# A change to a kernel

A Trainium2 kernel in raw Bass. Each change is traced through the code before it is run; then its result is given, and at the end why.

## The inputs

The reference program's inputs, by name, type and shape:

~~~text
x: float32 [6250, 256]
src: int32 [200000]
dst: int32 [200000]
edge_weight: float32 [200000]
L0_gnn_weight: float32 [256, 256]
L0_gnn_bias: float32 [256]
L0_mix_Wq: float32 [256, 256]
L0_mix_bq: float32 [256]
L0_mix_Wk: float32 [256, 256]
L0_mix_bk: float32 [256]
L0_mix_Wv: float32 [256, 256]
L0_mix_bv: float32 [256]
L0_mix_Wo: float32 [256, 256]
L0_mix_bo: float32 [256]
L0_mix_W1: float32 [256, 1024]
L0_mix_b1: float32 [1024]
L0_mix_W2: float32 [1024, 256]
L0_mix_b2: float32 [256]
L0_mix_ln1_g: float32 [256]
L0_mix_ln1_b: float32 [256]
L0_mix_ln2_g: float32 [256]
L0_mix_ln2_b: float32 [256]
L0_ffn_gamma: float32 [256]
L0_ffn_beta: float32 [256]
L0_ffn_Wr: float32 [256, 8]
L0_ffn_br: float32 [8]
L0_ffn_W1: float32 [8, 256, 512]
L0_ffn_b1: float32 [8, 512]
L0_ffn_W2: float32 [8, 512, 256]
L0_ffn_b2: float32 [8, 256]
~~~

## The kernel

This version passes the check below. Parts that the changes do not touch are left out, as marked.

~~~python
import concourse.bass as bass
from concourse import mybir
from contextlib import ExitStack
F32 = mybir.dt.float32
F32R = mybir.dt.float32r
I32 = mybir.dt.int32
U32 = mybir.dt.uint32
ALU = mybir.AluOpType
ACT = mybir.ActivationFunctionType
ds = bass.ds
P = 128
N = 6250
NE = 200000
D = 256
KC = D // P
NH = 8
DH = D // NH
FF = 1024
FC = FF // P
E = 8
H = 512
HC = H // P
EPS = 1e-5
NB = -(-N // P)
LASTN = N - (NB - 1) * P
GB = 4
FULL = NB // GB
assert NB == FULL * GB + 1
EC = -(-NE // P)
TAILE = NE - (P - 1) * EC
SH = 8
SCAT_STEPS = -(-EC // (2 * SH))
ECP = SCAT_STEPS * 2 * SH
GT = 4
GS = GT * P
NG = (P * EC + GS * NB) // GS
HALF_G = 2
GATHER_STEPS = -(-NG // (2 * HALF_G))
NG = GATHER_STEPS * 2 * HALF_G
NT = NG * GT
HT = HALF_G * GT
CARRY = 2 * HALF_G
ZERO_DMAS = 16
STATB = 7
assert NB % STATB == 0
def wait(eng, sem, value, passed=None):
    eng.wait_ge(sem, value)
def wait_apart(eng, sem, value, passed):
    eng.wait_ge(sem, value)
    eng.sem_inc(passed, 1)
class Chain:
    def __init__(self, eng, sem, passed=None):
        self.eng, self.sem, self.base, self.off, self.k, self.passed = eng, sem, 0, 0, 0, passed
    def __call__(self, ins, apart=False):
        self.k += 1
        ins.then_inc(self.sem, 1)
        (wait_apart if apart else wait)(self.eng, self.sem, self.off + (self.base + self.k), self.passed)
    def turn(self, i, per):
        self.base, self.off, self.k = self.base + self.k, i * per, 0
    def end_turn(self, per):
        assert self.k == per, (self.k, per)
    def after(self, turns, per):
        self.base, self.off, self.k = self.base + turns * per, 0, 0
def over_groups(eng, chain, per, body):
    if chain is not None:
        chain.turn(0, 0)
    with eng.Fori(0, FULL) as g:
        if chain is not None:
            chain.off, chain.k = g * per, 0
        body(g, GB)
        if chain is not None:
            chain.end_turn(per)
    if chain is not None:
        chain.after(FULL, per)
    body(FULL, 1)
LO_CREDIT, GELU_CREDIT, DOWN_CREDIT, READ_CREDIT = 2, 1, 2 * GB, GB
PREPARE_SEQ = 4 + 2 + 3 + 4 + 4
def over_pairs(eng, chain, per, body):
    assert FULL % 2 == 0
    if chain is not None:
        chain.turn(0, 0)
    with eng.Fori(0, FULL // 2 - 1) as i:
        if chain is not None:
            chain.off, chain.k = i * per, 0
        over_pairs.turn = i
        for k in range(2):
            body(i * 2 + k, k, GB, GB)
        if chain is not None:
            chain.end_turn(per)
    if chain is not None:
        chain.after(FULL // 2 - 1, per)
    body(FULL - 2, 0, GB, GB)
    body(FULL - 1, 1, GB, 1)
    body(FULL, 0, 1, 0)
def program(nc, x, src, dst, edge_weight, gnn_w, gnn_b, Wq, bq, Wk, bk, Wv, bv, Wo, bo,
            W1, b1, W2, b2, ln1_g, ln1_b, ln2_g, ln2_b, gamma, beta, Wr, br, eW1, eb1, eW2, eb2, out):
    support = nc.dram_tensor("support", (NB * P, D), F32).ap()
    slots = nc.dram_tensor("slots", (P * NT + (ECP - EC) * P, 4), F32).ap()
    xnb = nc.dram_tensor("xnb", (NB * P, D), F32).ap()
    resid = nc.dram_tensor("resid", (NB * P, D), F32).ap()
    agg = nc.dram_tensor("agg", ((NB + NG) * P, D), F32).ap()
    ctx = ExitStack()
    with ctx:
        def sem(name):
            return ctx.enter_context(nc.semaphore(name))
        def alloc(stack, name, shape, dt=F32):
            return stack.enter_context(nc.sbuf_tensor(name, shape, dt))
        ident = alloc(ctx, "ident", [P, P])
        iota_row = alloc(ctx, "iota_row", [P, P])
        ones = alloc(ctx, "ones", [P, P])
        eps_col = alloc(ctx, "eps_col", [P, 1])
        ps = [ctx.enter_context(nc.psum_tensor(f"ps{i}", [P, 512], F32)) for i in range(8)]
        early = ExitStack()
        R = alloc(early, "R", [P, NB, D])
        mv = alloc(early, "mv", [P, NB, 2])
        rstd = alloc(early, "rstd", [P, NB])
        rec = alloc(early, "rec", [P, ECP, 4])
        pos_i = alloc(early, "pos_i", [P, ECP], I32)
        cnt = alloc(early, "cnt", [P, NB])
        base = alloc(early, "base", [P, NB])
# ... lines 121 to 125 left out
        iota_g = alloc(early, "iota_g", [P, NG])
        keep = alloc(early, "keep", [P, NG])
        dest_f = alloc(early, "dest_f", [P, NG])
        dest_i = alloc(early, "dest_i", [P, NG], I32)
# ... lines 130 to 132 left out
        st_rec = [alloc(early, f"st_rec{h}", [P, SH, 4]) for h in range(2)]
        st_pos = [alloc(early, f"st_pos{h}", [P, SH], I32) for h in range(2)]
        st_tab = [alloc(early, f"st_tab{h}", [P, HT, 4]) for h in range(2)]
        big = alloc(early, "big", [P, 2, HT, D])
        rows = [big[:, h, :, :] for h in range(2)]
        uT = big[:, :, :, :].rearrange("p h t d -> p (h t d)").rearrange("p (f t) -> p f t", f=FC)
        mid = alloc(early, "mid", [P, 2, HT * P])
        hot = [mid[:, h, :].rearrange("p (t n) -> p t n", t=HT) for h in range(2)]
        xn = mid[:, 0, :].rearrange("p (t d) -> p t d", t=GB)
        xnT = mid[:, 1, :].rearrange("p (c t) -> p c t", c=KC)
        carry = alloc(early, "carry", [P, CARRY, D])
        wg_sb = alloc(early, "wg_sb", [P, KC, D])
        wkv_sb = alloc(early, "wkv_sb", [P, KC, 2 * D])
# ... lines 146 to 159 left out
        ksum = alloc(early, "ksum", [P, KC])
        ksel = alloc(early, "ksel", [P, KC, P])
        stats = alloc(early, "stats", [P, STATB, 6])
        smv = alloc(early, "smv", [P, STATB, 2])
        gmv = alloc(early, "gmv", [P, GB, 2])
        grs = alloc(early, "grs", [P, GB])
        edge = ExitStack()
        hi = alloc(edge, "hi", [P, EC])
        ea = alloc(edge, "ea", [P, EC])
        eb = alloc(edge, "eb", [P, EC])
        ec = alloc(edge, "ec", [P, EC])
        gflags = ea[:, 0:3 * NG].rearrange("p (k g) -> p k g", k=3)
        edge.close()
        qneg = alloc(early, "qneg", [P, KC, GB * P])
        qphi = alloc(early, "qphi", [P, KC, GB * P])
        attnT = alloc(early, "attnT", [P, KC, GB * P])
        h1 = alloc(early, "h1", [P, GB, D])
        tmp = alloc(early, "tmp", [P, GB, D])
# ... lines 178 to 211 left out
        consts = sem("consts")
# ... lines 213 to 225 left out
        flags_summed = sem("flags_summed")
        pos_done = sem("pos_done")
        dest_done = sem("dest_done")
# ... lines 229 to 266 left out
        mix_done = sem("mix_done")
        tab_in = [sem(f"tab_in{h}") for h in range(2)]
        gathered = [sem(f"gathered{h}") for h in range(2)]
        hot_done = [sem(f"hot_done{h}") for h in range(2)]
        summed = [sem(f"summed{h}") for h in range(2)]
        carried = sem("carried")
        agg_stored = [sem(f"agg_stored{c}") for c in range(CARRY)]
        xnb_ready = sem("xnb_ready")
        xnb_stored = sem("xnb_stored")
        resid_stored = sem("resid_stored")
        late_in = sem("late_in")
        stage_in = [sem(f"stage_in{k}") for k in range(2)]
        whi_done = sem("whi_done")
# ... lines 280 to 302 left out
        MIXW_DMAS = 18
        LATE_DMAS = 6
        block = ctx.enter_context(nc.Block())
        @block.sync
        def _(sp):
# ... lines 308 to 319 left out
                sp.dma_start(row_b[:, n, :], a.partition_broadcast(P)).then_inc(mixw_in, 16)
            sp.dma_start(bkv_b[:, 0:D], bk.partition_broadcast(P)).then_inc(mixw_in, 16)
            sp.dma_start(bkv_b[:, D:2 * D], bv.partition_broadcast(P)).then_inc(mixw_in, 16)
            with nc.allow_non_contiguous_dma(reason="bias columns, a few kilobytes"):
                sp.dma_start(bq_col[:, :], bq.rearrange("(c p) -> p c", p=P)).then_inc(mixw_in, 16)
                sp.dma_start(b1_col[:, :], b1.rearrange("(c p) -> p c", p=P)).then_inc(mixw_in, 16)
            sp.wait_ge(pos_done, 1)
            def stage(it, h):
                col = it * (2 * SH) + h * SH
                sp.dma_start(st_rec[h][:, :, :], rec[:, ds(col, SH), :]).then_inc(staged[h], 16)
                sp.dma_start(st_pos[h][:, :], pos_i[:, ds(col, SH)]).then_inc(staged[h], 16)
            for h in range(2):
                stage(0, h)
            with sp.Fori(1, SCAT_STEPS) as it:
                for h in range(2):
                    sp.wait_ge(scattered[h], it * (16 * SH))
                    stage(it, h)
            for h in range(2):
                sp.wait_ge(scattered[h], SCAT_STEPS * 16 * SH)
            table = slots[0:P * NT, :].rearrange("(p t) c -> p t c", p=P)
            def load_slots(it, h):
                sp.dma_start(st_tab[h][:, :, :], table[:, ds(it * (2 * HT) + h * HT, HT), :]).then_inc(tab_in[h], 16)
            for h in range(2):
                load_slots(0, h)
            with sp.Fori(1, GATHER_STEPS) as it:
                for h in range(2):
                    sp.wait_ge(gathered[h], it * (16 * HT))
                    sp.wait_ge(hot_done[h], it)
                    load_slots(it, h)
            sp.wait_ge(carried, NG)
            for h in range(2):
                sp.wait_ge(gathered[h], GATHER_STEPS * 16 * HT)
            for c in range(CARRY):
                sp.wait_ge(agg_stored[c], NG // CARRY * 16)
            sp.wait_ge(resid_stored, 16 * (FULL + 1))
            sp.wait_ge(xnb_stored, 16 * (FULL + 1))
            for n, a in enumerate((gamma, beta)):
                sp.dma_start(lrow_b[:, n, :], a.partition_broadcast(P)).then_inc(late_in, 16)
            sp.dma_start(br_b[:, :], br.partition_broadcast(P)).then_inc(late_in, 16)
            sp.dma_start(eb2_sb[:, :], eb2).then_inc(late_in, 16)
# ... lines 360 to 364 left out
                    sp.wait_ge(wlo_done, 2 * (e - 1) + 1)
                sp.dma_start(work[:, 2 * (e % 2), :].rearrange("p (c n) -> p c n", c=KC),
                             eW1[e, :, :].rearrange("(c p) n -> p c n", p=P)).then_inc(stage_in[e % 2], 16)
                sp.dma_start(work[:, 2 * (e % 2) + 1, :].rearrange("p (c n) -> p c n", c=HC),
                             eW2[e, :, :].rearrange("(c p) n -> p c n", p=P)).then_inc(stage_in[e % 2], 16)
            sp.wait_ge(wlo_done, 2 * E + 1)
            def store_group(g, k, nb):
                sp.wait_ge(down_read, g * (E * GB) + (E * nb + READ_CREDIT))
                if nb == GB:
                    sp.dma_start(out[ds(g * (GB * P), GB * P), :].rearrange("(t p) d -> p t d", p=P),
                                 y[k]).then_inc(out_stored[k], 16)
                else:
                    sp.dma_start(out[g * (GB * P):N, :], y[k][0:LASTN, 0, :]).then_inc(out_stored[k], 16)
            def load_group(n, k, nb, before):
                row = n * (GB * P)
                if before:
                    sp.wait_ge(zt_done, n * KC)
                for to, a in ((ag, agg), (xb, xnb)):
                    sp.dma_start(to[:, 0:nb, :], a[ds(row, nb * P), :].rearrange("(t p) d -> p t d", p=P)).then_inc(group_in[k], 16)
                if before == 2:
                    sp.wait_ge(out_stored[k], (n // 2 if isinstance(n, int) else before_pairs[0]) * 16)
                sp.dma_start(y[k][:, 0:nb, :], resid[ds(row, nb * P), :].rearrange("(t p) d -> p t d", p=P)).then_inc(group_in[k], 16)
            before_pairs = [0]
            load_group(0, 0, GB, 0)
# ... lines 389 to 398 left out
            store_group(FULL, 0, 1)
            sp.wait_ge(out_stored[0], 16 * (FULL // 2 + 1))
            sp.wait_ge(out_stored[1], 16 * (FULL // 2))
        @block.gpsimd
        def _(pool):
# ... lines 404 to 410 left out
                                   pattern=[[1, P]], channel_multiplier=-1))
            bv3 = blockones[:, :].rearrange("p (h d) -> p h d", d=DH)
            seq(pool.affine_select(out=bv3, in_=ones[:, :].rearrange("p (h d) -> p h d", d=DH), compare_op=ALU.is_ge,
                                   fill=0.0, base=0, pattern=[[-DH, P // DH], [0, DH]], channel_multiplier=1))
            pool.affine_select(out=bv3, in_=bv3, compare_op=ALU.is_ge, fill=0.0, base=DH - 1,
                               pattern=[[DH, P // DH], [0, DH]], channel_multiplier=-1).then_inc(consts, 1)
            if ECP > EC:
                pool.iota(pos_i[:, EC:ECP], [[P, ECP - EC]], base=P * NT, channel_multiplier=1).then_inc(consts, 1)
            pool.wait_ge(slots_zero, 16 * ZERO_DMAS)
            with pool.Fori(0, SCAT_STEPS) as it:
                for h in range(2):
                    wait_apart(pool, staged[h], it * 32 + 32, pool_passed)
                    for j in range(SH):
                        pool.indirect_dma_start(
                            out=slots, out_offset=bass.IndirectOffsetOnAxis(ap=st_pos[h][:, j:j + 1], axis=0),
                            in_=st_rec[h][:, j, :], in_offset=None).then_inc(scattered[h], 16)
            pool.wait_ge(sup_stored, 16 * (FULL + 1))
            def gather(it, h):
                wait_apart(pool, tab_in[h], it * 16 + 16, pool_passed)
                for j in range(HT):
                    pool.indirect_dma_start(
                        out=rows[h][:, j, :], out_offset=None, in_=support,
                        in_offset=bass.IndirectOffsetOnAxis(ap=st_tab[h][:, j, 0:1].bitcast(I32), axis=0)
                    ).then_inc(gathered[h], 16)
            pool.wait_ge(mix_done, FULL + 1)
            for h in range(2):
                gather(0, h)
            with pool.Fori(1, GATHER_STEPS) as it:
                for h in range(2):
                    pool.wait_ge(summed[h], it * HALF_G)
                    gather(it, h)
        @block.tensor
        def _(pe):
            pe.wait_ge(consts, 1)
            pe.wait_ge(counts_done, 1)
            pe.matmul(ps[6][:, 0:NB], lhsT=tri[:, :], rhs=cnt[:, :], start=True, stop=True)
            pe.matmul(ps[6][:, 64:64 + NB], lhsT=ones[:, :], rhs=cnt[:, :], start=True, stop=True)
            pe.matmul(ps[6][0:NB, 128:129], lhsT=cnt[:, :], rhs=ones[:, 0:1], start=True, stop=True).then_inc(sums_ready, 1)
            pe.wait_ge(gb_done, 1)
            pe.matmul(ps[5][0:NB, 0:1], lhsT=tri[0:NB, 0:NB], rhs=gcol[0:NB, 0:1], start=True, stop=True).then_inc(sg_ready, 1)
            pe.wait_ge(flags_done, 1)
            for k, bank in enumerate((6, 7, 5)):
                last = pe.matmul(ps[bank][:, 0:NG], lhsT=ones[0:NB, :], rhs=gflags[0:NB, k, :], start=True, stop=True)
            last.then_inc(flags_summed, 1)
            pe.wait_ge(dest_done, 1)
            def transposes(nb, source, banks, done):
                for c in range(KC):
                    for j in range(nb):
                        last = pe.transpose(ps[banks[c]][:, j * P:(j + 1) * P], source[:, j, c * P:(c + 1) * P], ident[:, :])
                last.then_inc(done, 1)
# ... lines 461 to 467 left out
                def products(j):
                    if j >= 2:
                        pe.wait_ge(kv_read, g * GB + (j - 1))
                        pe.wait_ge(sup_read, g * GB + (j - 1))
                    for c in range(KC):
                        last = pe.matmul(ps[2 + j % 2][:, :], lhsT=xnT[:, c, j * P:(j + 1) * P], rhs=wkv_sb[:, c, :],
                                         start=(c == 0), stop=(c == KC - 1))
                    last.then_inc(kv_done, 1)
                    for c in range(KC):
                        last = pe.matmul(ps[4 + j % 2 * 2][:, 0:D], lhsT=xnT[:, c, j * P:(j + 1) * P],
                                         rhs=wg_sb[:, c, :], start=(c == 0), stop=(c == KC - 1))
                    last.then_inc(sup_done, 1)
                def accumulate(j):
                    pe.wait_ge(kphi_done, g * GB + (j + 1))
                    for c in range(KC):
                        last = pe.matmul(ps[5][:, c * (P + 4):c * (P + 4) + P + 1], lhsT=kphi[0:rowsn, j % 2, c * P:(c + 1) * P],
                                         rhs=vaug[0:rowsn, j % 2, c, 0:P + 1], start=False, stop=False, skip_group_check=True)
                    last.then_inc(acc_done, 1)
# ... lines 486 to 490 left out
            over_groups(pe, None, 0, pass1)
            pe.matmul(ps[5][:, 0:2 * (P + 4)], lhsT=zeros[:, 0:P], rhs=zeros[:, 0:2 * (P + 4)], start=False, stop=True).then_inc(kvacc_done, 1)
            pe.wait_ge(kvbd_done, 1)
            def pass2(g, nb):
                T = nb * P
# ... lines 496 to 531 left out
            def sum_half(it, h, wait_free):
                pe.wait_ge(hot_done[h], it + 1)
                pe.wait_ge(gathered[h], it * (16 * HT) + 16 * HT)
                for q in range(HALF_G):
                    c = h * HALF_G + q
                    if wait_free:
                        pe.wait_ge(carried, it * CARRY + (c + 1 - CARRY))
                    for t in range(GT):
                        k = q * GT + t
                        last = pe.matmul(ps[c][:, 0:D], lhsT=hot[h][:, k, :], rhs=rows[h][:, k, :],
                                         start=(t == 0), stop=(t == GT - 1))
                    last.then_inc(summed[h], 1)
# ... lines 544 to 549 left out
            def split_product(to, a, b, first=True, last=True):
                for n, (s, m) in enumerate(((0, 0), (0, 1), (1, 0))):
                    ins = pe.matmul(to, lhsT=a(s), rhs=b(m), start=(first and n == 0), stop=(last and n == 2))
                return ins
# ... lines 554 to 586 left out
            def up(g, e, k, nb):
                T = nb * P
                for f in range(HC):
                    c = e * HC + f
                    if f == 0:
                        pe.wait_ge(gelu_done, g * (E * HC) + (c + GELU_CREDIT))
                    if f == 3:
                        pe.wait_ge(gelu_done, g * (E * HC) + (c - 2 + GELU_CREDIT))
                    for kc in range(KC):
                        last = split_product(ps[f % 3][:, 0:T], lambda s: up_w[s][:, e, kc, f * P:(f + 1) * P],
                                             lambda m: z_s[m][:, k, kc, 0:T], kc == 0, kc == KC - 1)
                    last.then_inc(up_done, 1)
            def down(g, e, nb):
                pe.wait_ge(lo_done, g * (E * HC) + (e * HC + HC + LO_CREDIT))
                for j in range(nb):
                    read = (e - 1) * nb + j + 1 if e else j + 1 - GB
                    pe.wait_ge(down_read, g * (E * GB) + (read + READ_CREDIT))
                    for f in range(HC):
                        last = split_product(ps[4 + j][:, 0:D], lambda s: hid_s[s][:, e % 2, f, j * P:(j + 1) * P],
                                             lambda m: down_w[m][:, e, f, :], f == 0, f == HC - 1)
                    last.then_inc(down_done, 1)
            def group(g, k, nb, nb_next):
                for e in range(E):
                    if e + 1 < E:
                        up(g, e + 1, k, nb)
                    elif nb_next:
                        up(g + 1, 0, 1 - k, nb_next)
                    down(g, e, nb)
                    if e == 0:
                        prepare(8, g, k, nb)
                    if nb_next:
                        prepare(e, g + 1, 1 - k, nb_next)
# ... lines 619 to 624 left out
        def _(act):
# ... lines 626 to 632 left out
            def copy_transposed(g, nb, wait, to, done):
                T = nb * P
                act.wait_ge(wait, g + 1)
                act.activation(to[:, 0, 0:T], ps[0][:, 0:T], ACT.Copy)
                act.activation(to[:, 1, 0:T], ps[1][:, 0:T], ACT.Copy).then_inc(done, 1)
            def pass1(g, nb):
                copy_transposed(g, nb, tr_done, xnT, trc_done)
                for j in range(nb):
                    n = g * GB + (j + 1)
                    act.wait_ge(kneg_done, n)
                    act.activation(kneg[:, j % 2, :], kneg[:, j % 2, :], ACT.Exp).then_inc(kexp_done, 1)
                    act.wait_ge(sup_done, n)
                    act.activation(sup_sb[:, j, :], ps[4 + j % 2 * 2][:, 0:D], ACT.Copy).then_inc(sup_read, 1)
                act.wait_ge(sup_read, g * GB + nb)
                act.dma_start(support[ds(g * (GB * P), nb * P), :].rearrange("(t p) d -> p t d", p=P),
                              sup_sb[:, 0:nb, :]).then_inc(sup_stored, 16)
                act.wait_ge(sup_stored, g * 16 + 16)
            over_groups(act, None, 0, pass1)
            def pass2(g, nb):
                T = nb * P
                copy_transposed(g, nb, tr2_done, xnT, trc2_done)
                act.wait_ge(xnb_ready, g + 1)
                act.dma_start(xnb[ds(g * (GB * P), T), :].rearrange("(t p) d -> p t d", p=P), sup_sb[:, 0:nb, :]).then_inc(xnb_stored, 16)
                for hh in range(KC):
                    act.wait_ge(qneg_done, g * KC + (hh + 1))
# ... lines 658 to 666 left out
                act.activation(grs[:, 0:nb], gmv[:, 0:nb, 1], ACT.Sqrt, bias=eps_col[:, 0:1]).then_inc(std2_done, 1)
                act.wait_ge(mix_done, g + 1)
                act.dma_start(resid[ds(g * (GB * P), T), :].rearrange("(t p) d -> p t d", p=P), h1[:, 0:nb, :]).then_inc(resid_stored, 16)
                act.wait_ge(resid_stored, g * 16 + 16)
            over_groups(act, None, 0, pass2)
            act.wait_ge(dest_done, 1)
            with act.Fori(0, GATHER_STEPS) as it:
                for c in range(CARRY):
                    where = act.value_load(dest_i[0:1, ds(it * CARRY + c, 1)], min_val=0, max_val=NB + NG - 1)
                    act.wait_ge(carried, it * CARRY + (c + 1))
                    act.dma_start(agg[ds(where * P, P), :], carry[:, c, :]).then_inc(agg_stored[c], 16)
            act.wait_ge(late_in, 16 * LATE_DMAS)
            act.activation(router_w[0][:, :, :], router_f[:, :, :], ACT.Copy).then_inc(whi_done, 1)
            for e in range(E):
                act.wait_ge(stage_in[e % 2], 32 * (e // 2 + 1))
                for n, w in enumerate((up_w, down_w)):
                    act.activation(w[0][:, e, :, :].rearrange("p c n -> p (c n)"), work[:, 2 * (e % 2) + n, :],
                                   ACT.Copy).then_inc(whi_done, 1)
            def prepare(slot, n, k, nb):
                T = nb * P
# ... lines 687 to 689 left out
                if slot in (2, 3):
                    c = slot - 2
                    act.wait_ge(zt_done, n * KC + (c + 1))
                    act.activation(z_s[0][:, k, c, 0:T], ps[3][:, 0:T], ACT.Copy).then_inc(zhi_done, 1)
                if slot == 5:
                    act.wait_ge(gap_done, n + 1)
                    act.activation(gw[:, 0:nb, 1], gw[:, 0:nb, 0], ACT.Exp).then_inc(exp_done, 1)
                if slot == 6:
                    act.wait_ge(wft_done, n + 1)
                    act.activation(wfT[:, 0:T], ps[3][0:E, 0:T], ACT.Copy).then_inc(wftc_done, 1)
            def hidden(g, e, nb):
                T = nb * P
                for f in range(HC):
# ... lines 703 to 710 left out
                    act.wait_ge(gelu_done, g * (E * HC) + (n + GELU_CREDIT))
                    act.activation(hid_s[0][:, e % 2, f, 0:T], hid[:, f % 2, 0:T], ACT.Copy).then_inc(hi_done, 1)
            def group(g, k, nb, nb_next):
                for e in range(E):
                    if e + 1 < E:
                        hidden(g, e + 1, nb)
                    elif nb_next:
                        hidden(g + 1, 0, nb_next)
                    if nb_next:
                        prepare(e, g + 1, 1 - k, nb_next)
# ... lines 721 to 725 left out
        def _(dve):
# ... lines 727 to 729 left out
            seq(dve.memset(eai[:, TAILE:EC], 0))
            dve.memset(ec[:, TAILE:EC], 0.0).then_inc(e_ready, 1)
            dve.memset(R[:, NB - 1, :], 0.0).then_inc(r_ready, 1)
            dve.memset(zeros[:, :], 0.0).then_inc(z_ready, 1)
            dve.memset(eps_col[:, :], EPS)
            dve.memset(vaug[:, :, :, P:P + 1], 1.0)
            dve.memset(carry[:, CARRY - 1, :], 0.0)
            seq(dve.memset(rec[:, :, :], 0.0))
            dve.wait_ge(edges_in, 16 * 6)
            dve.tensor_copy(out=rec[:, 0:EC, 0].bitcast(I32), in_=eai)
            seq(dve.tensor_copy(out=rec[:, 0:EC, 2], in_=ec[:, :]))
            dve.tensor_scalar(out=eai, in0=ebi, scalar1=7, scalar2=None, op0=ALU.logical_shift_right)
            seq(dve.tensor_scalar(out=eci, in0=ebi, scalar1=127, scalar2=None, op0=ALU.bitwise_and))
            dve.tensor_copy(out=hi[:, :], in_=eai)
            seq(dve.tensor_copy(out=rec[:, 0:EC, 1], in_=eci))
            dve.wait_ge(consts, 1)
            seq.turn(0, 0)
            with dve.Fori(0, NB) as b:
                seq.off, seq.k = b * 1, 0
                seq(dve.tensor_scalar(out=ea[:, :], in0=hi[:, :], scalar1=iota_row[:, ds(b, 1)], scalar2=None,
                                      op0=ALU.is_equal, op1=ALU.add, accum_out=cnt[:, ds(b, 1)]))
            seq.after(NB, 1)
            dve.sem_inc(counts_done, 1)
            dve.wait_ge(sums_ready, 1)
            def groups_of(count, out_f, out_i):
                seq(dve.tensor_scalar(out=out_i, in0=count, scalar1=float(GS - 1), scalar2=None, op0=ALU.add))
                seq(dve.tensor_scalar(out=out_i, in0=out_i, scalar1=GS.bit_length() - 1, scalar2=None, op0=ALU.logical_shift_right))
                seq(dve.tensor_scalar(out=out_f, in0=out_i, scalar1=1.0, scalar2=None, op0=ALU.max))
# ... lines 758 to 767 left out
            seq(dve.tensor_tensor(out=gcol[0:NB, 2:3], in0=gcol[0:NB, 1:2], in1=gcol[0:NB, 0:1], op=ALU.add))
            seq(dve.tensor_scalar(out=gcol[0:NB, 3:4], in0=gcol[0:NB, 2:3], scalar1=-1.0, scalar2=None, op0=ALU.add))
            for k, (col, op) in enumerate(((2, ALU.is_ge), (1, ALU.is_equal), (3, ALU.is_equal))):
                seq(dve.tensor_scalar(out=gflags[0:NB, k, :], in0=iota_g[0:NB, :], scalar1=gcol[0:NB, col:col + 1],
                                      scalar2=None, op0=op))
            dve.sem_inc(flags_done, 1)
            dve.wait_ge(flags_summed, 1)
            seq.turn(0, 0)
            with dve.Fori(0, NB) as b:
                seq.off, seq.k = b * 3, 0
                seq(dve.tensor_scalar(out=ea[:, :], in0=hi[:, :], scalar1=iota_row[:, ds(b, 1)], scalar2=None, op0=ALU.is_equal))
                seq(dve.tensor_tensor_scan(out=ec[:, :], data0=ones[:, 0:1].to_broadcast([P, EC]), data1=ea[:, :],
                                           initial=base[:, ds(b, 1)], op0=ALU.mult, op1=ALU.add), apart=True)
                seq(dve.copy_predicated(eb[:, :], eai, ec[:, :]))
            seq.after(NB, 3)
            seq(dve.tensor_copy(out=eai, in_=eb[:, :]))
            seq(dve.tensor_scalar(out=eci, in0=eai, scalar1=2, scalar2=127, op0=ALU.logical_shift_right, op1=ALU.bitwise_and))
            seq(dve.tensor_scalar(out=eb[:, :], in0=eci, scalar1=float(NT), scalar2=None, op0=ALU.mult))
            seq(dve.tensor_scalar(out=eci, in0=eai, scalar1=9, scalar2=None, op0=ALU.logical_shift_right))
            seq(dve.scalar_tensor_tensor(out=eb[:, :], in0=eci, scalar=float(GT), in1=eb[:, :], op0=ALU.mult, op1=ALU.add))
            seq(dve.tensor_scalar(out=eci, in0=eai, scalar1=3, scalar2=None, op0=ALU.bitwise_and))
            dve.wait_ge(consts, 1 + (ECP > EC))
            dve.tensor_tensor(out=pos_i[:, 0:EC], in0=eci, in1=eb[:, :], op=ALU.add).then_inc(pos_done, 1)
            dve.wait_ge(flags_summed, 1)
            dve.tensor_scalar(out=keep[:, :], in0=ps[7][:, 0:NG], scalar1=-1.0, scalar2=1.0, op0=ALU.mult, op1=ALU.add)
            seq(dve.tensor_scalar(out=iota_g[:, :], in0=iota_g[:, :], scalar1=float(NB), scalar2=None, op0=ALU.add))
            seq(dve.tensor_tensor(out=dest_f[:, :], in0=ps[6][:, 0:NG], in1=iota_g[:, :], op=ALU.subtract))
            seq(dve.tensor_tensor(out=dest_f[:, :], in0=dest_f[:, :], in1=ps[5][:, 0:NG], op=ALU.mult))
            dve.tensor_tensor(out=dest_i[:, :], in0=dest_f[:, :], in1=iota_g[:, :], op=ALU.add).then_inc(dest_done, 1)
            dve.wait_ge(x_in, 32)
            seq.turn(0, 0)
            with dve.Fori(0, NB // STATB) as t:
                seq.off, seq.k = t * 3, 0
                for j in range(STATB):
                    last = dve.bn_stats(out=stats[:, j, :], in_=R[:, ds(t * STATB + j, 1), :].rearrange("p a d -> p (a d)"))
# ... lines 803 to 811 left out
            def normalise(g, nb, to, source, dynamic):
                for j in range(nb):
                    n = g * GB + j
                    s = source[:, ds(n, 1), :].rearrange("p a d -> p (a d)") if dynamic else source[:, j, :]
                    last = dve.tensor_scalar(out=to[:, j, :], in0=s, scalar1=mv[:, ds(n, 1), 0:1].rearrange("p a d -> p (a d)"),
                                             scalar2=rstd[:, ds(n, 1)], op0=ALU.subtract, op1=ALU.mult)
                return last
            dve.wait_ge(mixw_in, 16 * MIXW_DMAS)
            def pass1(g, nb):
                normalise(g, nb, xn, R, True).then_inc(xn_done, 1)
                for j in range(nb):
                    n = g * GB + (j + 1)
# ... lines 824 to 844 left out
            def wide(row, nb):
                return row_b[:, row:row + 1, :].to_broadcast([P, nb, D])
# ... lines 847 to 868 left out
            def pass2(g, nb):
                T = nb * P
                normalise(g, nb, xn, R, True).then_inc(xn2_done, 1)
                dve.wait_ge(xn2_done, g + 1)
                dve.tensor_tensor(out=sup_sb[:, 0:nb, :], in0=xn[:, 0:nb, :], in1=wide(6, nb), op=ALU.add).then_inc(xnb_ready, 1)
# ... lines 874 to 911 left out
                seq(layer_norm(nb, tmp, (row_b[:, 4, :], row_b[:, 5, :]), lambda j: tmp[:, j, :], var2_done, std2_done, g))
                dve.tensor_tensor(out=h1[:, 0:nb, :], in0=tmp[:, 0:nb, :], in1=R[:, ds(g * GB, nb), :], op=ALU.add).then_inc(mix_done, 1)
            PASS2_SEQ = 14
            dve.wait_ge(sup_stored, 16 * (FULL + 1))
            over_groups(dve, seq, PASS2_SEQ, pass2)
            dve.wait_ge(mix_done, FULL + 1)
            def select(it, h, wait_free):
                dve.wait_ge(tab_in[h], it * 16 + 16)
                if wait_free:
                    dve.wait_ge(summed[h], it * HALF_G)
                for k in range(HT):
                    last = dve.tensor_scalar(out=hot[h][:, k, :], in0=iota_row[:, :], scalar1=st_tab[h][:, k, 1:2],
                                             scalar2=st_tab[h][:, k, 2:3], op0=ALU.is_equal, op1=ALU.mult)
                last.then_inc(hot_done[h], 1)
            def carry_on(it, h, wait_stored):
                for q in range(HALF_G):
                    c = h * HALF_G + q
                    dve.wait_ge(summed[h], it * HALF_G + (q + 1))
                    if wait_stored:
                        dve.wait_ge(agg_stored[c], it * 16)
                    dve.scalar_tensor_tensor(out=carry[:, c, :], in0=carry[:, (c - 1) % CARRY, :],
                                             scalar=keep[:, ds(it * CARRY + c, 1)], in1=ps[c][:, 0:D],
                                             op0=ALU.mult, op1=ALU.add).then_inc(carried, 1)
                    dve.wait_ge(carried, it * CARRY + (c + 1))
            def step(it, stored_before, stored):
                select(it, 0, True)
                carry_on(it - 1, 1, stored_before)
                select(it, 1, True)
                carry_on(it, 0, stored)
            select(0, 0, False)
            select(0, 1, False)
            carry_on(0, 0, False)
            step(1, False, True)
            with dve.Fori(2, GATHER_STEPS) as it:
                step(it, True, True)
# ... lines 947 to 952 left out
            dve.tensor_tensor(out=router_w[1][:, :, :], in0=router_f[:, :, :], in1=router_w[0][:, :, :].bitcast(F32),
                              op=ALU.subtract).then_inc(wlo_done, 1)
            for e in range(E):
                for n, w in enumerate((up_w, down_w)):
                    dve.wait_ge(whi_done, 2 * e + n + 2)
                    dve.tensor_tensor(out=w[1][:, e, :, :].rearrange("p c n -> p (c n)"), in0=work[:, 2 * (e % 2) + n, :],
                                      in1=w[0][:, e, :, :].rearrange("p c n -> p (c n)").bitcast(F32),
                                      op=ALU.subtract).then_inc(wlo_done, 1)
            def prepare(slot, n, k, nb, pair):
                T = nb * P
                if slot == 0:
# ... lines 964 to 973 left out
                    dve.tensor_scalar(out=lrs[:, 0:nb], in0=lmv[:, 0:nb, 1], scalar1=1.0 + EPS, scalar2=EPS * EPS,
                                      op0=ALU.mult, op1=ALU.add).then_inc(var_t, 1)
                if slot == 1:
                    dve.wait_ge(std_t, n + 1)
# ... lines 978 to 986 left out
                if slot in (2, 3):
                    c = slot - 2
                    dve.wait_ge(zhi_done, n * KC + (c + 1))
                    dve.tensor_tensor(out=z_s[1][:, k, c, 0:T], in0=ps[3][:, 0:T], in1=z_s[0][:, k, c, 0:T].bitcast(F32),
                                      op=ALU.subtract).then_inc(zlo_done, 1)
                if slot == 4:
                    dve.wait_ge(logit_done, n + 1)
# ... lines 994 to 1000 left out
                    seq(last)
                    dve.tensor_tensor(out=gw[:, 0:nb, 0], in0=top[:, 0:nb, 1], in1=top[:, 0:nb, 0], op=ALU.subtract).then_inc(gap_done, 1)
                if slot == 5:
                    seq(dve.tensor_copy(out=topf[:, 0:nb, :], in_=topi[:, 0:nb, 0:2]))
# ... lines 1005 to 1024 left out
            def low_parts(g, e, nb):
                for f in range(HC):
                    dve.wait_ge(hi_done, g * (E * HC) + (e * HC + f + 1))
                    dve.tensor_tensor(out=hid_s[1][:, e % 2, f, 0:nb * P], in0=hid[:, f % 2, 0:nb * P],
                                      in1=hid_s[0][:, e % 2, f, 0:nb * P].bitcast(F32), op=ALU.subtract).then_inc(lo_done, 1)
            def add_expert(g, e, k, nb):
                for j in range(nb):
                    n = e * nb + j + 1
                    dve.wait_ge(down_done, g * (E * GB) + (n + DOWN_CREDIT))
                    if e:
                        dve.wait_ge(down_read, g * (E * GB) + (n - nb + READ_CREDIT))
                    dve.scalar_tensor_tensor(out=y[k][:, j, :], in0=ps[4 + j][:, 0:D], scalar=wfull[k][:, j, e:e + 1],
                                             in1=y[k][:, j, :], op0=ALU.mult, op1=ALU.add).then_inc(down_read, 1)
# ... lines 1038 to 1054 left out
_OUT = ("out", (N, D))
_NAMES = ["x", "src", "dst", "edge_weight", "L0_gnn_weight", "L0_gnn_bias", "L0_mix_Wq", "L0_mix_bq", "L0_mix_Wk",
# ... lines 1057 to 1059 left out
def kernel(**inputs):
# ... lines 1061 to 1065 left out
    for name in _NAMES:
        a = np.ascontiguousarray(inputs[name])
        arrays["in_" + name] = a
        args.append(nc.dram_tensor("in_" + name, a.shape, mybir.dt.from_np(a.dtype), kind="ExternalInput").ap())
    out = nc.dram_tensor(_OUT[0], _OUT[1], F32, kind="ExternalOutput").ap()
# ... lines 1071 to 1074 left out
~~~

## The check

Each version is built for the chip and then run in the instruction-level simulator with its race detector on. The run must end, and the outputs must be finite and agree with the reference within bounds. A version can fail by a data race, a semaphore race, a deadlock, NaN or inf, wrong values, a read of memory that it has not written, or a refusal by the build. The simulator fills memory that was never written with NaN and refuses most reads of bytes that still belong to an earlier tile. The race detector takes semaphore waits and drains, with what follows from them, as order. Queue order serves between TensorE's matmuls and transposes, except in the row-tile case below; on another engine it does not order a compute instruction's write after an earlier compute instruction's read, whatever the distance. It also counts as data races, when nothing orders them, two engines on one PSUM bank and 32-partition quadrant, reads included; two matmuls from different row tiles of one tiling mode into one bank and quadrant; and two Pool instructions in which different Q7 cores both read or both write the same 16 partitions, the cores being counted from each operand's start partition. A wait on an engine's compute instruction covers its earlier compute instructions. Most reads of SBUF or PSUM bytes last written under another tensor's name are refused, padding included.

## Change 1, to the kernel above

~~~diff
--- before.py
+++ after.py
@@ -31,15 +31,20 @@
 SH = 8
 SCAT_STEPS = -(-EC // (2 * SH))
 ECP = SCAT_STEPS * 2 * SH
-GT = 4
+PARTS = 7
+PART_STEPS = SCAT_STEPS // PARTS
+PC = ECP // PARTS
+assert SCAT_STEPS == PARTS * PART_STEPS and ECP - PC < EC
+GT = 2
 GS = GT * P
 NG = (P * EC + GS * NB) // GS
-HALF_G = 2
+HALF_G = 4
 GATHER_STEPS = -(-NG // (2 * HALF_G))
 NG = GATHER_STEPS * 2 * HALF_G
 NT = NG * GT
 HT = HALF_G * GT
 CARRY = 2 * HALF_G
+assert NG % 2 == 0 and NG // 2 <= 512
 ZERO_DMAS = 16
 STATB = 7
 assert NB % STATB == 0
@@ -98,7 +103,7 @@
     slots = nc.dram_tensor("slots", (P * NT + (ECP - EC) * P, 4), F32).ap()
     xnb = nc.dram_tensor("xnb", (NB * P, D), F32).ap()
     resid = nc.dram_tensor("resid", (NB * P, D), F32).ap()
-    agg = nc.dram_tensor("agg", ((NB + NG) * P, D), F32).ap()
+    agg = nc.dram_tensor("agg", (NB * P, D), F32).ap()
     ctx = ExitStack()
     with ctx:
         def sem(name):
@@ -111,7 +116,7 @@
         eps_col = alloc(ctx, "eps_col", [P, 1])
         ps = [ctx.enter_context(nc.psum_tensor(f"ps{i}", [P, 512], F32)) for i in range(8)]
         early = ExitStack()
-        R = alloc(early, "R", [P, NB, D])
+        R = alloc(early, "R", [P, NB + 1, D])
         mv = alloc(early, "mv", [P, NB, 2])
         rstd = alloc(early, "rstd", [P, NB])
         rec = alloc(early, "rec", [P, ECP, 4])
@@ -136,6 +141,7 @@
         big = alloc(early, "big", [P, 2, HT, D])
         rows = [big[:, h, :, :] for h in range(2)]
         uT = big[:, :, :, :].rearrange("p h t d -> p (h t d)").rearrange("p (f t) -> p f t", f=FC)
+        gflags = big[:, :, :, :].rearrange("p h t d -> p (h t d)")[:, 0:3 * NG].rearrange("p (k g) -> p k g", k=3)
         mid = alloc(early, "mid", [P, 2, HT * P])
         hot = [mid[:, h, :].rearrange("p (t n) -> p t n", t=HT) for h in range(2)]
         xn = mid[:, 0, :].rearrange("p (t d) -> p t d", t=GB)
@@ -163,12 +169,12 @@
         smv = alloc(early, "smv", [P, STATB, 2])
         gmv = alloc(early, "gmv", [P, GB, 2])
         grs = alloc(early, "grs", [P, GB])
+        pads = alloc(early, "pads", [P, ECP - EC], I32)
         edge = ExitStack()
-        hi = alloc(edge, "hi", [P, EC])
+        hi = alloc(edge, "hi", [P, ECP])
         ea = alloc(edge, "ea", [P, EC])
         eb = alloc(edge, "eb", [P, EC])
         ec = alloc(edge, "ec", [P, EC])
-        gflags = ea[:, 0:3 * NG].rearrange("p (k g) -> p k g", k=3)
         edge.close()
         qneg = alloc(early, "qneg", [P, KC, GB * P])
         qphi = alloc(early, "qphi", [P, KC, GB * P])
@@ -270,7 +276,8 @@
         hot_done = [sem(f"hot_done{h}") for h in range(2)]
         summed = [sem(f"summed{h}") for h in range(2)]
         carried = sem("carried")
-        agg_stored = [sem(f"agg_stored{c}") for c in range(CARRY)]
+        sum_kept = sem("sum_kept")
+        agg_stored = [sem(f"agg_stored{k}") for k in range(2)]
         xnb_ready = sem("xnb_ready")
         xnb_stored = sem("xnb_stored")
         resid_stored = sem("resid_stored")
@@ -323,17 +330,26 @@
             with nc.allow_non_contiguous_dma(reason="bias columns, a few kilobytes"):
                 sp.dma_start(bq_col[:, :], bq.rearrange("(c p) -> p c", p=P)).then_inc(mixw_in, 16)
                 sp.dma_start(b1_col[:, :], b1.rearrange("(c p) -> p c", p=P)).then_inc(mixw_in, 16)
-            sp.wait_ge(pos_done, 1)
             def stage(it, h):
                 col = it * (2 * SH) + h * SH
                 sp.dma_start(st_rec[h][:, :, :], rec[:, ds(col, SH), :]).then_inc(staged[h], 16)
                 sp.dma_start(st_pos[h][:, :], pos_i[:, ds(col, SH)]).then_inc(staged[h], 16)
-            for h in range(2):
-                stage(0, h)
-            with sp.Fori(1, SCAT_STEPS) as it:
+            def restage(it):
                 for h in range(2):
                     sp.wait_ge(scattered[h], it * (16 * SH))
                     stage(it, h)
+            sp.wait_ge(pos_done, 1)
+            for h in range(2):
+                stage(0, h)
+            with sp.Fori(1, PART_STEPS) as it:
+                restage(it)
+            with sp.Fori(1, PARTS - 1) as part:
+                sp.wait_ge(pos_done, part + 1)
+                with sp.Fori(0, PART_STEPS) as it:
+                    restage(part * PART_STEPS + it)
+            sp.wait_ge(pos_done, PARTS + 1)
+            with sp.Fori(SCAT_STEPS - PART_STEPS, SCAT_STEPS) as it:
+                restage(it)
             for h in range(2):
                 sp.wait_ge(scattered[h], SCAT_STEPS * 16 * SH)
             table = slots[0:P * NT, :].rearrange("(p t) c -> p t c", p=P)
@@ -349,8 +365,10 @@
             sp.wait_ge(carried, NG)
             for h in range(2):
                 sp.wait_ge(gathered[h], GATHER_STEPS * 16 * HT)
-            for c in range(CARRY):
-                sp.wait_ge(agg_stored[c], NG // CARRY * 16)
+            sp.wait_ge(sum_kept, NG)
+            FIRST = 2 * GB
+            for k, (lo, hi_) in enumerate(((0, FIRST), (FIRST, NB))):
+                sp.dma_start(agg[lo * P:hi_ * P, :].rearrange("(t p) d -> p t d", p=P), R[:, lo:hi_, :]).then_inc(agg_stored[k], 16)
             sp.wait_ge(resid_stored, 16 * (FULL + 1))
             sp.wait_ge(xnb_stored, 16 * (FULL + 1))
             for n, a in enumerate((gamma, beta)):
@@ -368,6 +386,8 @@
                 sp.dma_start(work[:, 2 * (e % 2) + 1, :].rearrange("p (c n) -> p c n", c=HC),
                              eW2[e, :, :].rearrange("(c p) n -> p c n", p=P)).then_inc(stage_in[e % 2], 16)
             sp.wait_ge(wlo_done, 2 * E + 1)
+            for k in range(2):
+                sp.wait_ge(agg_stored[k], 16)
             def store_group(g, k, nb):
                 sp.wait_ge(down_read, g * (E * GB) + (E * nb + READ_CREDIT))
                 if nb == GB:
@@ -414,8 +434,7 @@
                                    fill=0.0, base=0, pattern=[[-DH, P // DH], [0, DH]], channel_multiplier=1))
             pool.affine_select(out=bv3, in_=bv3, compare_op=ALU.is_ge, fill=0.0, base=DH - 1,
                                pattern=[[DH, P // DH], [0, DH]], channel_multiplier=-1).then_inc(consts, 1)
-            if ECP > EC:
-                pool.iota(pos_i[:, EC:ECP], [[P, ECP - EC]], base=P * NT, channel_multiplier=1).then_inc(consts, 1)
+            pool.iota(pads[:, :], [[P, ECP - EC]], base=P * NT, channel_multiplier=1).then_inc(consts, 1)
             pool.wait_ge(slots_zero, 16 * ZERO_DMAS)
             with pool.Fori(0, SCAT_STEPS) as it:
                 for h in range(2):
@@ -449,8 +468,10 @@
             pe.wait_ge(gb_done, 1)
             pe.matmul(ps[5][0:NB, 0:1], lhsT=tri[0:NB, 0:NB], rhs=gcol[0:NB, 0:1], start=True, stop=True).then_inc(sg_ready, 1)
             pe.wait_ge(flags_done, 1)
-            for k, bank in enumerate((6, 7, 5)):
-                last = pe.matmul(ps[bank][:, 0:NG], lhsT=ones[0:NB, :], rhs=gflags[0:NB, k, :], start=True, stop=True)
+            for k in range(3):
+                for half in range(2):
+                    last = pe.matmul(ps[2 * k + half][:, 0:NG // 2], lhsT=ones[0:NB, :],
+                                     rhs=gflags[0:NB, k, half * (NG // 2):(half + 1) * (NG // 2)], start=True, stop=True)
             last.then_inc(flags_summed, 1)
             pe.wait_ge(dest_done, 1)
             def transposes(nb, source, banks, done):
@@ -670,11 +691,13 @@
                 act.wait_ge(resid_stored, g * 16 + 16)
             over_groups(act, None, 0, pass2)
             act.wait_ge(dest_done, 1)
+            act.wait_ge(mix_done, FULL + 1)
             with act.Fori(0, GATHER_STEPS) as it:
                 for c in range(CARRY):
-                    where = act.value_load(dest_i[0:1, ds(it * CARRY + c, 1)], min_val=0, max_val=NB + NG - 1)
+                    where = act.value_load(dest_i[0:1, ds(it * CARRY + c, 1)], min_val=0, max_val=NB)
                     act.wait_ge(carried, it * CARRY + (c + 1))
-                    act.dma_start(agg[ds(where * P, P), :], carry[:, c, :]).then_inc(agg_stored[c], 16)
+                    act.activation(R[:, ds(where, 1), :].rearrange("p a d -> p (a d)"), carry[:, c, :],
+                                   ACT.Copy).then_inc(sum_kept, 1)
             act.wait_ge(late_in, 16 * LATE_DMAS)
             act.activation(router_w[0][:, :, :], router_f[:, :, :], ACT.Copy).then_inc(whi_done, 1)
             for e in range(E):
@@ -734,19 +757,20 @@
             dve.memset(eps_col[:, :], EPS)
             dve.memset(vaug[:, :, :, P:P + 1], 1.0)
             dve.memset(carry[:, CARRY - 1, :], 0.0)
+            dve.memset(hi[:, EC:ECP], 0.0)
             seq(dve.memset(rec[:, :, :], 0.0))
             dve.wait_ge(edges_in, 16 * 6)
             dve.tensor_copy(out=rec[:, 0:EC, 0].bitcast(I32), in_=eai)
             seq(dve.tensor_copy(out=rec[:, 0:EC, 2], in_=ec[:, :]))
             dve.tensor_scalar(out=eai, in0=ebi, scalar1=7, scalar2=None, op0=ALU.logical_shift_right)
             seq(dve.tensor_scalar(out=eci, in0=ebi, scalar1=127, scalar2=None, op0=ALU.bitwise_and))
-            dve.tensor_copy(out=hi[:, :], in_=eai)
+            dve.tensor_copy(out=hi[:, 0:EC], in_=eai)
             seq(dve.tensor_copy(out=rec[:, 0:EC, 1], in_=eci))
             dve.wait_ge(consts, 1)
             seq.turn(0, 0)
             with dve.Fori(0, NB) as b:
                 seq.off, seq.k = b * 1, 0
-                seq(dve.tensor_scalar(out=ea[:, :], in0=hi[:, :], scalar1=iota_row[:, ds(b, 1)], scalar2=None,
+                seq(dve.tensor_scalar(out=ea[:, :], in0=hi[:, 0:EC], scalar1=iota_row[:, ds(b, 1)], scalar2=None,
                                       op0=ALU.is_equal, op1=ALU.add, accum_out=cnt[:, ds(b, 1)]))
             seq.after(NB, 1)
             dve.sem_inc(counts_done, 1)
@@ -771,29 +795,41 @@
                 seq(dve.tensor_scalar(out=gflags[0:NB, k, :], in0=iota_g[0:NB, :], scalar1=gcol[0:NB, col:col + 1],
                                       scalar2=None, op0=op))
             dve.sem_inc(flags_done, 1)
+            mask, count, slot = ea[:, 0:PC], ec[:, 0:PC], eb[:, 0:PC]
+            mask_i, slot_i, low_i = eai[:, 0:PC], eai[:, 0:PC], eci[:, 0:PC]
+            SHIFT = GT.bit_length() - 1
+            PART_SEQ = NB * 4 + 6
+            seq.turn(0, 0)
+            dve.wait_ge(consts, 2)
+            with dve.Fori(0, PARTS) as part:
+                with dve.Fori(0, NB) as b:
+                    seq.off, seq.k = part * PART_SEQ + b * 4, 0
+                    seq(dve.tensor_scalar(out=mask, in0=hi[:, ds(part * PC, PC)], scalar1=iota_row[:, ds(b, 1)],
+                                          scalar2=None, op0=ALU.is_equal))
+                    seq(dve.tensor_tensor_scan(out=count, data0=ones[:, 0:1].to_broadcast([P, PC]), data1=mask,
+                                               initial=base[:, ds(b, 1)], op0=ALU.mult, op1=ALU.add), apart=True)
+                    seq(dve.copy_predicated(slot, mask_i, count))
+                    seq(dve.tensor_copy(out=base[:, ds(b, 1)], in_=count[:, PC - 1:PC]))
+                seq.off, seq.k = part * PART_SEQ + NB * 4, 0
+                seq(dve.tensor_copy(out=slot_i, in_=slot))
+                seq(dve.tensor_scalar(out=low_i, in0=slot_i, scalar1=SHIFT, scalar2=P - 1, op0=ALU.logical_shift_right,
+                                      op1=ALU.bitwise_and))
+                seq(dve.tensor_scalar(out=slot, in0=low_i, scalar1=float(NT), scalar2=None, op0=ALU.mult))
+                seq(dve.tensor_scalar(out=low_i, in0=slot_i, scalar1=GS.bit_length() - 1, scalar2=None,
+                                      op0=ALU.logical_shift_right))
+                seq(dve.scalar_tensor_tensor(out=slot, in0=low_i, scalar=float(GT), in1=slot, op0=ALU.mult, op1=ALU.add))
+                seq(dve.tensor_scalar(out=low_i, in0=slot_i, scalar1=GT - 1, scalar2=None, op0=ALU.bitwise_and))
+                dve.tensor_tensor(out=pos_i[:, ds(part * PC, PC)], in0=low_i, in1=slot, op=ALU.add).then_inc(pos_done, 1)
+            seq.after(PARTS, PART_SEQ)
+            dve.tensor_copy(out=pos_i[:, EC:ECP], in_=pads[:, :]).then_inc(pos_done, 1)
             dve.wait_ge(flags_summed, 1)
-            seq.turn(0, 0)
-            with dve.Fori(0, NB) as b:
-                seq.off, seq.k = b * 3, 0
-                seq(dve.tensor_scalar(out=ea[:, :], in0=hi[:, :], scalar1=iota_row[:, ds(b, 1)], scalar2=None, op0=ALU.is_equal))
-                seq(dve.tensor_tensor_scan(out=ec[:, :], data0=ones[:, 0:1].to_broadcast([P, EC]), data1=ea[:, :],
-                                           initial=base[:, ds(b, 1)], op0=ALU.mult, op1=ALU.add), apart=True)
-                seq(dve.copy_predicated(eb[:, :], eai, ec[:, :]))
-            seq.after(NB, 3)
-            seq(dve.tensor_copy(out=eai, in_=eb[:, :]))
-            seq(dve.tensor_scalar(out=eci, in0=eai, scalar1=2, scalar2=127, op0=ALU.logical_shift_right, op1=ALU.bitwise_and))
-            seq(dve.tensor_scalar(out=eb[:, :], in0=eci, scalar1=float(NT), scalar2=None, op0=ALU.mult))
-            seq(dve.tensor_scalar(out=eci, in0=eai, scalar1=9, scalar2=None, op0=ALU.logical_shift_right))
-            seq(dve.scalar_tensor_tensor(out=eb[:, :], in0=eci, scalar=float(GT), in1=eb[:, :], op0=ALU.mult, op1=ALU.add))
-            seq(dve.tensor_scalar(out=eci, in0=eai, scalar1=3, scalar2=None, op0=ALU.bitwise_and))
-            dve.wait_ge(consts, 1 + (ECP > EC))
-            dve.tensor_tensor(out=pos_i[:, 0:EC], in0=eci, in1=eb[:, :], op=ALU.add).then_inc(pos_done, 1)
-            dve.wait_ge(flags_summed, 1)
-            dve.tensor_scalar(out=keep[:, :], in0=ps[7][:, 0:NG], scalar1=-1.0, scalar2=1.0, op0=ALU.mult, op1=ALU.add)
-            seq(dve.tensor_scalar(out=iota_g[:, :], in0=iota_g[:, :], scalar1=float(NB), scalar2=None, op0=ALU.add))
-            seq(dve.tensor_tensor(out=dest_f[:, :], in0=ps[6][:, 0:NG], in1=iota_g[:, :], op=ALU.subtract))
-            seq(dve.tensor_tensor(out=dest_f[:, :], in0=dest_f[:, :], in1=ps[5][:, 0:NG], op=ALU.mult))
-            dve.tensor_tensor(out=dest_i[:, :], in0=dest_f[:, :], in1=iota_g[:, :], op=ALU.add).then_inc(dest_done, 1)
+            for half in range(2):
+                cols = slice(half * (NG // 2), (half + 1) * (NG // 2))
+                bucket, is_first, is_last = [ps[2 * k + half][:, 0:NG // 2] for k in (0, 1, 2)]
+                dve.tensor_scalar(out=keep[:, cols], in0=is_first, scalar1=-1.0, scalar2=1.0, op0=ALU.mult, op1=ALU.add)
+                seq(dve.tensor_scalar(out=dest_f[:, cols], in0=bucket, scalar1=-float(NB), scalar2=None, op0=ALU.add))
+                seq(dve.tensor_tensor(out=dest_f[:, cols], in0=dest_f[:, cols], in1=is_last, op=ALU.mult))
+            dve.tensor_scalar(out=dest_i[:, :], in0=dest_f[:, :], scalar1=float(NB), scalar2=None, op0=ALU.add).then_inc(dest_done, 1)
             dve.wait_ge(x_in, 32)
             seq.turn(0, 0)
             with dve.Fori(0, NB // STATB) as t:
@@ -923,21 +959,21 @@
                     last = dve.tensor_scalar(out=hot[h][:, k, :], in0=iota_row[:, :], scalar1=st_tab[h][:, k, 1:2],
                                              scalar2=st_tab[h][:, k, 2:3], op0=ALU.is_equal, op1=ALU.mult)
                 last.then_inc(hot_done[h], 1)
-            def carry_on(it, h, wait_stored):
+            def carry_on(it, h, wait_kept):
                 for q in range(HALF_G):
                     c = h * HALF_G + q
                     dve.wait_ge(summed[h], it * HALF_G + (q + 1))
-                    if wait_stored:
-                        dve.wait_ge(agg_stored[c], it * 16)
+                    if wait_kept:
+                        dve.wait_ge(sum_kept, it * CARRY + (c + 1 - CARRY))
                     dve.scalar_tensor_tensor(out=carry[:, c, :], in0=carry[:, (c - 1) % CARRY, :],
                                              scalar=keep[:, ds(it * CARRY + c, 1)], in1=ps[c][:, 0:D],
                                              op0=ALU.mult, op1=ALU.add).then_inc(carried, 1)
                     dve.wait_ge(carried, it * CARRY + (c + 1))
-            def step(it, stored_before, stored):
+            def step(it, kept_before, kept):
                 select(it, 0, True)
-                carry_on(it - 1, 1, stored_before)
+                carry_on(it - 1, 1, kept_before)
                 select(it, 1, True)
-                carry_on(it, 0, stored)
+                carry_on(it, 0, kept)
             select(0, 0, False)
             select(0, 1, False)
             carry_on(0, 0, False)
~~~

### Trace

1. The diff in order.
   - Constants: `GT` 4→2, `HALF_G` 2→4, `PARTS=7`.
   - `agg` shrinks to NB blocks and `R` gains one block.
   - `gflags` moves from `ea` to `big`; `pads` is new; `hi` widens to ECP.
   - Semaphores: `sum_kept` is new and `agg_stored` becomes two.
   - SP stages by part, stores `agg` from `R`, and waits `agg_stored` after `wlo_done`.
   - Pool iota goes to `pads`.
   - PE flag sums go to ps[0..5].
   - ACT copies `carry` into `R[where]`.
   - DVE ranks by part, computes `keep` and `dest` by halves, and `carry_on` waits on `sum_kept`.

2. Constants. NB=49, FULL=12, EC=1563, SCAT_STEPS=98, ECP=1568, PART_STEPS=14, PC=224, and ECP-PC=1344<1563. NG starts at 212608//256=830; GATHER_STEPS=104; NG=832, NT=1664, HT=8, CARRY=8, NG//2=416. Both asserts hold. 416 fp32 fit a 2 KiB bank.

3. Space. `R` grows by 1024 B, `carry` by 4096 B, and `iota_g`, `keep`, `dest_f`, `dest_i` by 4·392·4=6272 B; the rest is tiny. The growth is about 11 KiB, and the early total cannot be formed because many allocations are left out.

4. Can staging run ahead of `pos_i`? SP waits `pos_done` 1, then stages it=0..13, columns 0..223. For part=1 it waits 2 and stages 14..27; for part=5 it waits 6 and stages 70..83. The last loop waits 8 and stages 84..97. DVE increments seven times in the loop and once after copying `pads`. The `scattered[h]` waits remain it·128. DVE writes only later columns meanwhile, so the parts are disjoint from the DMA reads.

5. Does the chain count hold? One part has 49·4+6=202 `seq` calls, and six are printed in the tail. Part 0 b=0 uses 1..4, b=48 ends at 196, and the tail takes 197..202; part 3 starts at offset 606, and part 6 ends at 1414. `seq.after(7, 202)` agrees. The unchained `tensor_tensor` reads `low_i` and `slot`; the next part rewrites `ec` only after `seq` on the mask, and that wait covers the earlier read.

6. Are the ranks right across parts? `base[:, b]` takes the last count of each part, so part 1 continues where part 0 ended. The five pad columns hold hi=0 from the new memset. They advance bucket 0 only in part 6, after its real edges, and their positions are overwritten from `pads`. `pads` was waited for by `consts` 2. That copy overwrites bytes from the same engine's preceding write. The VectorE queue is FIFO; the check's stated exception concerns writes after reads, so this is a small residual doubt.

7. Does `gflags` collide? It needs 3·832=2496 of the 4096 floats in `big`. DVE writes it and PE reads it before `flags_summed`; gathers reach `big` only after `mix_done`. DVE now ranks while PE reads, but it touches `ea`, `eb` and `ec`, no longer `gflags`.

8. PSUM flag sums. k=0 uses banks 0 and 1, k=1 uses 2 and 3, and k=2 uses 4 and 5. The earlier sum in ps[5] was consumed before `flags_done`, as far as printed (758 to 767 are left out). Each DVE instruction has one PSUM input. PE waits `dest_done` before pass1. A last group gives (bucket−49)·1+49, its bucket; any other gives 49, the spare block of `R`. Trailing unused groups also give 49. Each bucket has at least one group by the `max`, so blocks 0..48 are all written.

9. Gather ring. `sum_half` uses ps[0..7]. For it=1, c=0 PE waits `carried` 1, and for it=103, c=7 it waits 824. DVE at it=1, c=0 waits `sum_kept` 1, so ACT has read `carry[0]`; at it=50, c=7 it waits 400. The memset covers `carry[:, 7]`, the first predecessor. `rows` are reused after `summed[h]` reaches it·4. PE it=1 needs `hot_done[0]` 2, which needs `summed[0]` 4, already met by it=0. No cycle appears.

10. ACT writes into `R`. `mix_done` 13 comes after every printed DVE read of `R` in pass2. Block 49 is rewritten many times by ACT alone. The Trainium skill gives ScalarE a strict FIFO queue, and the final bytes are immaterial there, since the `agg` stores read only blocks 0 to 48; the same small doubt as in step 6 remains. SP waits `sum_kept` 832 before reading `R`.

11. Who guards `R` while the two `agg` DMAs read it? Old SP code waited all `agg_stored` before `sp.dma_start(lrow_b[:, n, :], ...)`. New code issues DMAs reading `R[:, 0:8, :]` and `R[:, 8:49, :]`, about 6.4 MB, and proceeds through `resid_stored` and `xnb_stored`, which ACT met before the gather. It then loads `lrow_b`, `br_b`, `eb2_sb` and `work`. ACT follows on `late_in` and `stage_in` and writes `up_w` and `down_w`; DVE writes their low parts. None of these waits includes `agg_stored`; the new wait stands after `wlo_done` 17. The Trainium skill's DMA page says to wait on the first DMA's completion semaphore before issuing the dependent DMA, and that the same queue is not a substitute.

12. Do those late tensors share bytes with `R`? Each half of `up_w` is E·KC·H·4=32768 B, so `up_w` and `down_w` take 131072 B. `hid_s` is 32768, `z_s` 16384, `y` 8192, `ag` and `xb` 8192, `hid` 4096, `work` 16384. The sum is 217088 B, above the roughly 212992 B usable, so late tensors overlay one another and must reuse the early region, `R`'s first 50 KiB included. The late allocation lines are left out.
    Could only tensors written after the new wait lie over `R`? `hid_s`, `z_s`, `hid`, `y`, `ag` and `xb` total 69632 B, so 51200 B could be covered, but only if weights, `work` and the `lrow_b` group all avoid it. The old order needed no such placement and the diff changes none. The overlap is likely but not shown.

13. Does the new wait protect DRAM? `load_group` reads `agg` only after both `agg_stored` reach 16, so that dependency closes. The wait protects the DRAM read, not the SBUF source.

14. Weighing. Counts, ranks, buckets and the carry ring close. The outstanding risk is step 11: weight loads or conversions writing bytes of `R` while the `agg` stores still read them, which the detector would report as a data race. Next come the same-engine rewrites of steps 6 and 10, then the unformed space total. The forecast is a data race, held with moderate confidence because the late layout is unseen.

Verdict before the run: it fails with a data race (chance of passing: 40 in 100).

### Result

The version failed with a data race.

~~~text
RaceCondition: Single-core race (core 0)
WRITE(pos_i) without proper synchronization with prior op WRITE(pos_i) which is DVE instruction #1502, but this WRITE is only synchronized with DVE instructions through #1501.
Prior Instruction I-5754 : DVE TensorTensor out=[dt.int32@pos_i_set:R[DVE_tmp_5759][[1568, 128], [1, 224]]] in=[dt.int32@ec_set:[[1563, 128], [1, 224]], dt.float32@eb_set:[[1563, 128], [1, 224]]] op=AluOpType.add  update:S[pos_done]++1
Current Instruction I-5763 : DVE TensorCopy out=[dt.int32@pos_i_set+1563:[[1568, 128], [1, 5]]] in=[dt.int32@pads_set:[[5, 128], [1, 5]]]  update:S[pos_done]++1
~~~

## Trying a fix

Step 6 met it as a doubt: I-5763 copies `pads` over `pos_i` columns 1563 to 1567, unordered after I-5754, instruction #1502, which writes 1344 to 1567. Step 10's ACT rewrites of `R` block 49 are the same slip. Each gets a wait on the previous write's own semaphore.

~~~diff
--- before.py
+++ after.py
@@ -699,4 +699,5 @@
                     act.activation(R[:, ds(where, 1), :].rearrange("p a d -> p (a d)"), carry[:, c, :],
                                    ACT.Copy).then_inc(sum_kept, 1)
+                    act.wait_ge(sum_kept, it * CARRY + (c + 1))
             act.wait_ge(late_in, 16 * LATE_DMAS)
             act.activation(router_w[0][:, :, :], router_f[:, :, :], ACT.Copy).then_inc(whi_done, 1)
@@ -822,4 +823,5 @@
                 dve.tensor_tensor(out=pos_i[:, ds(part * PC, PC)], in0=low_i, in1=slot, op=ALU.add).then_inc(pos_done, 1)
             seq.after(PARTS, PART_SEQ)
+            dve.wait_ge(pos_done, PARTS)
             dve.tensor_copy(out=pos_i[:, EC:ECP], in_=pads[:, :]).then_inc(pos_done, 1)
             dve.wait_ge(flags_summed, 1)
~~~

`pos_done` reaches 7 only when the last part's add is complete, and the copy then gives the 8 that SP awaits. The new ACT wait asks for 1 to 832, each given by the copy just before it, so neither wait can deadlock. No space changes. The main risk is the one of steps 11 and 12, which the first race may have hidden: late tensors likely lie over `R` while the `agg` stores read it. Chance of passing: 57 in 100.

The patched version passed the check.

The run confirms that, with these two waits in place, nothing else in this version fails the check; it was not run on a chip. The `pos_done` wait cures the reported race. The ACT wait was not tested alone; it also orders copies into different blocks of `R`, which need no order among themselves. The forecast's late tensors over `R` were a guess at left-out lines; the run reported no such race.

## Why change 1 failed

The rule follows from the check's text, which takes waits and drains, with what follows from them, as order and grants queue order only between TensorE instructions: two VectorE writes to the same bytes need between them a wait that covers the first write, through its own increment or that of a later compute instruction of that engine, directly or by way of another engine that waited for it, or a drain. The last chained wait covers only the instructions up to the preceding `low_i` one, #1501, and `seq.after(PARTS, PART_SEQ)` waits for nothing. Before the change the writes were disjoint: DVE wrote `pos_i[:, 0:EC]` and Pool's iota wrote `pos_i[:, EC:ECP]`.

Whether a chip would be harmed is unclear. The Trainium skill's VectorE page denies that the DRAIN is a visibility fence, but its measurements are of same-engine read-after-write, not of two writes.

The trace in hindsight. The main cause given was wrong: step 11, the `agg` stores against reuse of `R`, decided the forecast. The patched version leaves that order as it is and passes, so the run shows no race there. Step 12's "must reuse the early region" rested on left-out allocations.

Step 6 named the exact pair, then called it "a small residual doubt" because "the check's stated exception concerns writes after reads". The check accepts waits and drains as order and grants queue order between TensorE instructions; this overlap of five columns has no wait at all. Step 14's "Next come the same-engine rewrites" ranks a pair unordered on every schedule below a layout guess.

Step 10's unwaited ACT rewrites of block 49 are a likely second race, since the wait through `carried` reaches back only to the copy `CARRY` turns earlier. The patched version orders them with `act.wait_ge(sum_kept, it * CARRY + (c + 1))`; no run tried them without it once the first race was mended.

To carry over. When a change moves a write onto another engine or widens a tile so that two writes on one queue other than TensorE's overlap, check that a wait which covers the first write, through its own increment or that of a later compute instruction of the engine, or a drain, stands between them. A chained wait just before the first write and a counter update in Python after it do not order the pair.
